# Moving the residual-plus-bias output staging from GpSimd to VectorE, one tile at a time

A Trainium2 kernel in raw Bass, reviewed for correctness before it was run.

## The reference

~~~python
import numpy as np
import jax
import jax.numpy as jnp
def _softmax(x, axis=-1):
    return jax.nn.softmax(x, axis=axis)
def _gelu(x):
    return jax.nn.gelu(x, approximate=True)
def _silu(x):
    return jax.nn.silu(x)
def _sigmoid(x):
    return jax.nn.sigmoid(x)
def _layernorm(x, axis=-1, eps=1e-05):
    m = jnp.mean(x, axis=axis, keepdims=True)
    v = jnp.var(x, axis=axis, keepdims=True)
    return (x - m) / jnp.sqrt(v + eps)
def _scatter_add(tgt, idx, src, axis=0):
    return tgt.at[idx].add(src)
def _segment_sum(src, seg, n):
    return jax.ops.segment_sum(src, seg, n)
kernel_name = 'mk_seq_preln_d1_jaxref_r8_dd3721'
def setup_inputs(seed: int=0):
    np.random.seed(seed)
    _w = jnp.asarray
    def _L0_attn_setup():
        import jax, jax.numpy as jnp
        import numpy as np
        B, L, D_IN, D_OUT, H, WIN = (1, 256, 128, 128, 16, 64)
        D_H = D_OUT // H
        key = jax.random.key(seed)
        ks = jax.random.split(key, 5)
        s = 0.02
        return {'x': jax.random.normal(ks[0], (B, L, D_IN), dtype=jnp.float32), 'Wq': jax.random.normal(ks[1], (D_IN, D_OUT), dtype=jnp.float32) * s, 'Wk': jax.random.normal(ks[2], (D_IN, D_OUT), dtype=jnp.float32) * s, 'Wv': jax.random.normal(ks[3], (D_IN, D_OUT), dtype=jnp.float32) * s, 'Wo': jax.random.normal(ks[4], (D_OUT, D_IN), dtype=jnp.float32) * s}
    _L0_attn_in = _L0_attn_setup()
    def _L0_ffn_setup():
        import jax, jax.numpy as jnp
        import numpy as np
        TOP_K = 2
        CAPACITY_FACTOR = 1.0
        key = jax.random.key(seed)
        ks = jax.random.split(key, 4)
        sl, bs, hs, ffn, E = (256, 8, 128, 512, 8)
        x = jax.random.normal(ks[0], (sl, bs, hs), dtype=jnp.float32)
        w_router = jax.random.normal(ks[1], (hs, E), dtype=jnp.float32) * 0.02
        w1 = jax.random.normal(ks[2], (E, hs, ffn), dtype=jnp.float32) * 0.02
        w2 = jax.random.normal(ks[3], (E, ffn, hs), dtype=jnp.float32) * 0.02
        bias = jnp.zeros((1, 1, hs), dtype=jnp.float32)
        return {'x': x, 'w_router': w_router, 'w1': w1, 'w2': w2, 'bias': bias}
    _L0_ffn_in = _L0_ffn_setup()
    _d = {'L0_attn_x': _L0_attn_in['x'], 'L0_attn_Wq': _L0_attn_in['Wq'], 'L0_attn_Wk': _L0_attn_in['Wk'], 'L0_attn_Wv': _L0_attn_in['Wv'], 'L0_attn_Wo': _L0_attn_in['Wo'], 'L0_ffn_w_router': _L0_ffn_in['w_router'], 'L0_ffn_w1': _L0_ffn_in['w1'], 'L0_ffn_w2': _L0_ffn_in['w2'], 'L0_ffn_bias': _L0_ffn_in['bias']}
    _x0 = _d['L0_attn_x']
    _d['L0_attn_x'] = jax.random.normal(jax.random.fold_in(jax.random.key(seed), 1), (8, 1024, 128), dtype=_x0.dtype)
    del _x0
    return _d
def reference(L0_attn_x, L0_attn_Wq, L0_attn_Wk, L0_attn_Wv, L0_attn_Wo, L0_ffn_w_router, L0_ffn_w1, L0_ffn_w2, L0_ffn_bias):
    def _L0_attn_ref(x, Wq, Wk, Wv, Wo):
        import jax, jax.numpy as jnp
        import numpy as np
        B, L, D_IN, D_OUT, H, WIN = (1, 256, 128, 128, 16, 64)
        D_H = D_OUT // H
        Bx, Lx, _ = x.shape
        W = min(WIN, Lx)
        scale = D_H ** (-0.5)
        def split_heads(t):
            return t.reshape(Bx, Lx, H, D_H).transpose(0, 2, 1, 3)
        q = split_heads(x @ Wq)
        k = split_heads(x @ Wk)
        v = split_heads(x @ Wv)
        offsets = jnp.arange(W) - (W - 1)
        idx = jnp.arange(Lx)[:, None] + offsets[None, :]
        invalid = idx < 0
        idx = jnp.clip(idx, 0, Lx - 1)
        k_win = jnp.take(k, idx, axis=2)
        v_win = jnp.take(v, idx, axis=2)
        scores = jnp.einsum('bhld,bhlwd->bhlw', q, k_win) * scale
        scores = jnp.where(invalid[None, None, :, :], -jnp.inf, scores)
        attn = jax.nn.softmax(scores, axis=-1)
        ctx = jnp.einsum('bhlw,bhlwd->bhld', attn, v_win)
        ctx = ctx.transpose(0, 2, 1, 3).reshape(Bx, Lx, D_OUT)
        return ctx @ Wo
    def _L0_ffn_ref(x, w_router, w1, w2, bias):
        import jax, jax.numpy as jnp
        import numpy as np
        TOP_K = 2
        CAPACITY_FACTOR = 1.0
        sl, bs, hs = x.shape
        E = w_router.shape[1]
        xf = x.reshape(-1, hs)
        T = xf.shape[0]
        capacity = int(CAPACITY_FACTOR * TOP_K * T / E)
        scores = jax.nn.softmax(xf @ w_router, axis=-1)
        expert_weights, top_experts = jax.lax.top_k(scores, TOP_K)
        flat_e = top_experts.reshape(-1)
        flat_w = expert_weights.reshape(-1)
        N = flat_e.shape[0]
        order = jnp.argsort(flat_e, stable=True)
        bin_ids = flat_e[order]
        tpe = jnp.zeros((E,), jnp.int32).at[flat_e].add(1)
        starts = jnp.cumsum(tpe) - tpe
        offsets = jnp.arange(N) - starts[bin_ids]
        valid = offsets < capacity
        slot = jnp.where(valid, bin_ids * capacity + offsets, E * capacity)
        src = order // TOP_K
        xb = jnp.zeros((E * capacity + 1, hs), x.dtype).at[slot].set(xf[src])
        xb = xb[:-1].reshape(E, capacity, hs)
        h = jax.nn.gelu(jnp.einsum('ech,ehf->ecf', xb, w1))
        y = jnp.einsum('ecf,efh->ech', h, w2).reshape(E * capacity, hs)
        yv = jnp.where(valid[:, None], y[jnp.minimum(slot, E * capacity - 1)], 0.0)
        out = jnp.zeros((T, hs), x.dtype).at[src].add(flat_w[order][:, None] * yv)
        return out.reshape(sl, bs, hs) + bias
    x = L0_attn_x
    x = x + _L0_attn_ref(_layernorm(x, axis=-1), L0_attn_Wq, L0_attn_Wk, L0_attn_Wv, L0_attn_Wo)
    x = x + _L0_ffn_ref(_layernorm(x, axis=-1), L0_ffn_w_router, L0_ffn_w1, L0_ffn_w2, L0_ffn_bias)
    return x
_drawn_inputs = setup_inputs
def setup_inputs(seed=0):
    import zlib
    import numpy as np
    out = dict(_drawn_inputs(seed))
    spreads = {'L0_ffn_bias': (0.0, 0.1)}
    factors = {'L0_attn_Wq': 8.0,
     'L0_attn_Wk': 8.0,
     'L0_attn_Wv': 8.0,
     'L0_attn_Wo': 7.971,
     'L0_ffn_w_router': 5.303,
     'L0_ffn_w1': 4.756,
     'L0_ffn_w2': 4.689}
    for name, (base, spread) in spreads.items():
        noise = np.random.default_rng([zlib.crc32(name.encode()), seed]).standard_normal(out[name].shape)
        drawn = base * np.exp(spread * noise) if base else spread * noise
        out[name] = jnp.asarray(drawn.astype(out[name].dtype))
    for name, factor in factors.items():
        out[name] = (out[name] * factor).astype(out[name].dtype)
    return out
~~~

## The kernel before

This version passed the check below.

Parts that the change does not touch are left out, as marked.

~~~python
import concourse.bass as bass
from concourse import mybir
from contextlib import ExitStack
F32 = mybir.dt.float32
F32R = mybir.dt.float32r
BF16 = mybir.dt.bfloat16
I32 = mybir.dt.int32
U32 = mybir.dt.uint32
ALU = mybir.AluOpType
ACT = mybir.ActivationFunctionType
AX = mybir.AxisListType
BATCH, SEQ, D = 8, 1024, 128
H, DH, WIN = 16, 8, 64
E, TOPK, F = 8, 2, 512
T = BATCH * SEQ
CAP = TOPK * T // E
P = 128
NTILE = T // P
TILES = SEQ // P
PAIRS = TILES // 2
NPAIR = NTILE // 2
BLK = WIN
HP = H // 2
QUADS = 4
HQ = H // QUADS
HALF = P // 2
UNIT = 2 * 512
STRIP = 32
ROW = D + E + 1
SPP = CAP // P
NEG = -1.0e30
EPS = 1e-5
MAGIC = float(0x5F3759DF)
LOWEST = -104.0
FC = F // P
START = 2
CHUNKS = SPP // 4
ADDED = 16 * 4 * CHUNKS // 2
LN_STEPS = 15
ROUTE_STEPS = 2 + 10 + 3 + 6
COUNTS_READ = 2 + 10 + 3 + 2
MASKS = 19
LATE = 25
def moe_block_kernel(nc, x, wq, wk, wv, wo, w_router, w1, w2, bias, out):
    ctx = ExitStack()
    with ctx:
        def sb(name, shape, dt=F32):
            return ctx.enter_context(nc.sbuf_tensor(name, shape, dt))
        def ps(name, shape):
            return ctx.enter_context(nc.psum_tensor(name, shape, F32))
        def sem(name):
            return ctx.enter_context(nc.semaphore(name))
        slots_dram = nc.dram_tensor("slots_dram", (E * CAP, ROW), F32, kind="Internal").ap()
# ... lines 54 to 114 left out
        with nc.sbuf_tensor("empty_rows", [P, SPP, ROW], F32) as empty_rows:
# ... lines 116 to 126 left out
        ATT, LOGITS, COUNTS, MAXIMA = 128, 256, 256, 384
# ... lines 128 to 130 left out
        ld_qkv = sem("ld_qkv")
        ld_w = sem("ld_w")
        ld_x = [sem(f"ld_x{i}") for i in range(2)]
        c_pool = sem("c_pool")
# ... lines 135 to 140 left out
        d_groups = sem("d_groups")
        d_init = sem("d_init")
        s_ln = sem("s_ln")
        s_xn = sem("s_xn")
# ... lines 145 to 163 left out
        s_att = sem("s_att")
        s_x2 = sem("s_x2")
        s_xbias = sem("s_xbias")
        s_out = sem("s_out")
        s_xn2 = sem("s_xn2")
        s_xn2T = sem("s_xn2T")
# ... lines 170 to 198 left out
        def _(sp):
            xr = x.rearrange("b (s p) d -> p (b s) d", p=P)
            sp.dma_start(x_sb[:, 0:16, :], xr[:, 0:16, :]).then_inc(ld_x[0], 16)
            for src, dst in ((wq, wq_sb), (wk, wk_sb), (wv, wv_sb)):
                sp.dma_start(dst[:, :], src).then_inc(ld_qkv, 16)
            sp.dma_start(wr_sb[:, :], w_router).then_inc(ld_w, 16)
            sp.wait_ge(s_xn, 1)
            wo4 = wo.rearrange("(j two d) n -> two j d n", two=2, d=DH)
            for two in range(2):
                for j in range(HP):
                    sp.dma_start(wo_sb[(two * HP + j) * DH:(two * HP + j + 1) * DH, :], wo4[two, j]).then_inc(ld_w, 16)
            sp.dma_start(bias_sb[:, :], bias.rearrange("a b d -> (a b) d").to_broadcast([P, D])).then_inc(ld_w, 16)
            sp.dma_start(x_sb[:, 16:NTILE, :], xr[:, 16:NTILE, :]).then_inc(ld_x[1], 16)
            sp.wait_ge(c_pool, LATE)
            for e in range(E):
                sp.dma_start(slots_dram[e * CAP:(e + 1) * CAP, :].rearrange("(p j) w -> p (j w)", p=P),
                             empty_rows[:, :, :].rearrange("p j w -> p (j w)")).then_inc(d_init, 16)
            sp.dma_start(out[T:T + CAP, :].rearrange("(p j) w -> p j w", p=P),
                         empty_rows[:, :, 0:D]).then_inc(d_init, 16)
            out_tiles = out[0:T, :].rearrange("(t p) d -> p t d", p=P)
            def put_out(n):
                sp.wait_ge(s_xbias, n + 1)
                sp.dma_start(out_tiles[:, bass.ds(2 * n, 2), :],
                             xbias[:, bass.ds(n % 2, 1)].rearrange("p o s d -> p (o s) d")).then_inc(s_out, 16)
            def stage(g):
                sp.wait_ge(s_slot, g + 1)
                sp.dma_start(send_rows[:, :, :], rows_sb[:, :, :]).then_inc(s_send, 16)
            def load_weights(e, r):
                sp.dma_start(w1_sb[:, r:r + 1, :], w1_e[:, bass.ds(e, 1), :]).then_inc(ld_e[r], 16)
                sp.dma_start(w2_sb[:, r:r + 1, :, :], w2_e[:, bass.ds(e, 1)]).then_inc(ld_e[r], 16)
            w1_e = w1.rearrange("e h f -> h e f")
            w2_e = w2.rearrange("e (c p) h -> p e c h", p=P)
            def sequence(b, first=False):
                for p in range(PAIRS):
                    if not (first and p == 0):
                        put_out(b * PAIRS + p - 1)
                if not first:
                    stage(b - 1)
            sequence(0, first=True)
            load_weights(0, 0)
            load_weights(1, 1)
            for b in range(1, BATCH):
                sequence(b)
            put_out(NPAIR - 1)
            slots_e = slots_dram.rearrange("(e p j) w -> p e (j w)", e=E, p=P)
            def load_slots(e, r):
                for c in range(CHUNKS):
                    sp.dma_start(xg[:, r:r + 1, 4 * c:4 * c + 4, :].rearrange("p o j w -> p o (j w)"),
                                 slots_e[:, bass.ds(e, 1), 4 * c * ROW:4 * (c + 1) * ROW]).then_inc(ld_g[r][c], 16)
            sp.wait_ge(s_out, 16 * NPAIR)
            sp.wait_ge(d_init, 16 * (E + 1))
            sp.wait_ge(s_scat, 16 * TOPK * NTILE)
            load_slots(0, 0)
            load_slots(1, 1)
            with sp.Fori(1, E // 2) as ee:
                for r in range(2):
                    sp.wait_ge(f_y, CHUNKS * (2 * ee - 1 + r))
                    sp.sem_inc(s_turn_sp, 1)
                    load_weights(2 * ee + r, r)
                    for i in range(2):
                        sp.wait_ge(f_add[i], ADDED * (2 * ee - 1 + r))
                        sp.sem_inc(s_turn_sp, 1)
                    load_slots(2 * ee + r, r)
        @block.gpsimd
        def _(pool):
# ... lines 264 to 288 left out
            pool.wait_ge(c_pool, MASKS)
            def late_constants():
                pool.affine_select(out=before[:, :], in_=before[:, :], compare_op=ALU.is_gt, fill=0.0, base=0,
                                   pattern=[[1, P]], channel_multiplier=-1).then_inc(c_pool, 1)
                pool.memset(empty_rows[:, :, :], 0.0).then_inc(c_pool, 1)
                pool.iota(rows_sb[:, :, ROW - 1].bitcast(I32), pattern=[[P, TILES]], base=-SEQ,
                          channel_multiplier=1).then_inc(c_pool, 1)
                pool.iota(erank[:, :], pattern=[[-1, E]], base=E, channel_multiplier=0,
                          allow_small_or_imprecise_dtypes=True).then_inc(c_pool, 1)
                pool.iota(eslot[:, :], pattern=[[CAP, E]], base=0, channel_multiplier=0,
                          allow_small_or_imprecise_dtypes=True).then_inc(c_pool, 1)
                pool.wait_ge(c_pool, LATE - 1)
                pool.iota(empty_rows[:, :, ROW - 1].bitcast(I32), pattern=[[1, SPP]], base=T,
                          channel_multiplier=SPP).then_inc(c_pool, 1)
            def send(rows, tiles):
                for j in tiles:
                    for k in range(2):
                        pool.indirect_dma_start(
                            out=slots_dram,
                            out_offset=bass.IndirectOffsetOnAxis(ap=slot_id[:, k, j:j + 1].bitcast(U32), axis=0),
                            in_=rows[:, j, :],
                            in_offset=None, bounds_check=E * CAP - 1, oob_is_err=False).then_inc(s_scat, 16)
            def leave(n, early=False):
                pool.wait_ge(s_x2, 2 * n + 2)
                if not early:
                    pool.wait_ge(s_out, 16 * n)
                pool.tensor_tensor(out=xbias[:, bass.ds(n % 2, 1)].rearrange("p o s d -> p (o s) d"),
                                   in0=x_sb[:, bass.ds(2 * n, 2), :],
                                   in1=bias_sb[:, :].unsqueeze(1).to_broadcast([P, 2, D]),
                                   op=ALU.add).then_inc(s_xbias, 1)
            def sends(b, t):
                if t == 1:
                    pool.wait_ge(s_send, START + 16 * (b - 1))
                    pool.sem_inc(s_turn_pool, 1)
                if 1 <= t < 5:
                    send(send_rows, range(2 * t - 2, 2 * t))
                if t == 6:
                    pool.wait_ge(s_scat, 16 * TOPK * TILES * (b - 1))
                    pool.sem_inc(s_sent, 1)
            def slot(b, t, first=False, second=False, last=False):
                g = b * TILES + t
                if t % 2 == 1 and not (first and t == 1):
                    leave(b * PAIRS + (t - 3) // 2, early=first and t < 5)
                if not (first or second):
                    sends(b, t)
            late_constants()
            pool.wait_ge(ld_w, 16 * 18)
            for t in range(TILES):
                slot(0, t, first=True)
            pool.wait_ge(d_init, 16 * (E + 1))
            for t in range(TILES):
                slot(1, t, second=True)
            for b in range(2, BATCH - 1):
                for t in range(TILES):
                    slot(b, t)
            for t in range(TILES):
                slot(BATCH - 1, t, last=True)
            leave(NPAIR - 1)
            pool.wait_ge(s_send, START + 16 * (BATCH - 1))
            pool.sem_inc(s_turn_pool, 1)
            send(send_rows, range(TILES))
            pool.wait_ge(s_scat, 16 * TOPK * TILES * (BATCH - 1))
            pool.sem_inc(s_sent, 1)
            pool.wait_ge(s_slot, BATCH)
            pool.sem_inc(s_turn_pool, 1)
            send(rows_sb, range(TILES))
            def add_results(ee, r):
                for c in range(CHUNKS):
                    pool.wait_ge(f_y_sb, 2 + (2 * ee + r) * CHUNKS + c + 1)
                    pool.sem_inc(s_turn_pool, 1)
                    pool.wait_ge(d_init, 16 * (E + 1))
                    for k in range(4):
                        pool.indirect_dma_start(
                            out=out,
                            out_offset=bass.IndirectOffsetOnAxis(
                                ap=xg[:, r, 4 * c + k, ROW - 1:ROW].bitcast(U32), axis=0),
                            in_=y_sb[:, c % 2, k, :],
                            in_offset=None, bounds_check=T + CAP - 1, oob_is_err=True,
                            compute_op=ALU.add).then_inc(f_add[c % 2], 16)
                pool.wait_ge(f_add[0], ADDED * (2 * ee + r + 1))
                pool.sem_inc(s_turn_pool, 1)
                pool.wait_ge(f_add[1], ADDED * (2 * ee + r + 1))
                pool.sem_inc(f_added, 1)
            pool.wait_ge(s_out, 16 * NPAIR)
            with pool.Fori(0, E // 2) as ee:
                for r in range(2):
                    add_results(ee, r)
        @block.scalar
        def _(act):
            def normed(n):
                b, p = n // PAIRS, n % PAIRS
                act.wait_ge(s_ln, 1 if b == 0 else max(b, 2))
                if n >= 2:
                    act.wait_ge(s_xnT, n - 1)
                for s in range(2):
                    last = nc.scalar.activation(xn[:, p % 2, s, :], x_sb[:, 2 * n + s, :], ACT.Identity,
                                                bias=ln1[:, b % 2, 0, 2 * p + s:2 * p + s + 1],
                                                scale=ln1[:, b % 2, 1, 2 * p + s:2 * p + s + 1])
                last.then_inc(s_xn, 1)
            def normed_again(b, h):
                act.wait_ge(s_ln, b + 2)
                act.wait_ge(s_send, START + 16 * (b - 1))
                for t in range(4 * h, 4 * h + 4):
                    last = nc.scalar.activation(rows_sb[:, t, 0:D], x_sb[:, (b - 1) * TILES + t, :], ACT.Identity,
                                                bias=ln2[:, t:t + 1], scale=rs_y[:, t:t + 1])
                last.then_inc(s_xn2, 1)
# ... lines 395 to 407 left out
            def values(n, p):
# ... lines 409 to 416 left out
                put(low, high, p, 2, 1, 0)
                put(low, high, (p + 1) % PAIRS, 0, 1, 1).then_inc(s_v_sb, 1)
            def exps(g, gp):
                act.wait_ge(s_scoresT, 2 * g + gp + 1)
# ... lines 421 to 431 left out
            def gate_exps(g):
                act.wait_ge(s_shift, g + 1)
                nc.scalar.activation(r_ex[:, :, :], r_sh[:, :, :], ACT.Exp).then_inc(s_rexp, 1)
            def slot(b, t, first=False, last=False):
                g = b * TILES + t
                if t == 5 and not first:
# ... lines 438 to 441 left out
                if not (first and t == 0):
                    weighted_out(g - 1)
                if t % 2 == 0 and (t < 4 or not last):
                    normed_T(b * PAIRS + (t + 4) // 2, (t + 4) // 2 % PAIRS)
                if t % 2 == 1 and (t < 5 or not last):
# ... lines 447 to 484 left out
            def slots_hi(q, c):
                act.wait_ge(f_xT, q + 1)
                nc.scalar.activation(xT_hl[:, c % 2, 0, :], slotsT_ps, ACT.Copy).then_inc(f_xT_hi, 1)
            def experts(ee, last=False):
                for c in range(2 * CHUNKS):
                    q = ee * 2 * CHUNKS + c
# ... lines 491 to 500 left out
        def _(dve):
# ... lines 502 to 509 left out
            def tile_stats(at, tile):
                return nc.vector.bn_stats(stats[:, at, :], x_sb[:, bass.ds(tile, 1), :].rearrange("p o d -> p (o d)"))
            def norms(chain, lo, hi, steps):
                m, v, y, a, d = mean[:, lo:hi], veps[:, lo:hi], rs_y[:, lo:hi], rs_a[:, lo:hi], diff[:, lo:hi]
                for step in steps:
                    chain.wait()
                    if step == 1:
                        nc.vector.tensor_tensor(out=m, in0=stats[:, lo:hi, 1], in1=stats[:, lo:hi, 4], op=ALU.add)
                        nc.vector.tensor_tensor(out=v, in0=stats[:, lo:hi, 2], in1=stats[:, lo:hi, 5], op=ALU.add)
                        chain.mark(nc.vector.tensor_tensor(out=d, in0=stats[:, lo:hi, 1], in1=stats[:, lo:hi, 4],
                                                           op=ALU.subtract))
                    elif step == 2:
                        nc.vector.tensor_scalar(m, m, 0.5, None, ALU.mult)
                        nc.vector.tensor_scalar(v, v, 1.0 / D, EPS, ALU.mult, ALU.add)
                        chain.mark(nc.vector.scalar_tensor_tensor(out=d, in0=d, scalar=0.25, in1=d,
                                                                  op0=ALU.mult, op1=ALU.mult))
                    elif step == 3:
                        chain.mark(nc.vector.tensor_tensor(out=v, in0=v, in1=d, op=ALU.add))
                    elif step == 4:
                        chain.mark(nc.vector.tensor_scalar(rs_i[:, lo:hi], v.bitcast(I32), 1, None,
                                                           ALU.logical_shift_right))
                    elif step == 5:
                        chain.mark(nc.vector.tensor_scalar(y.bitcast(I32), rs_i[:, lo:hi], -1.0, MAGIC, ALU.mult, ALU.add))
                    elif step % 3 == 0:
                        chain.mark(nc.vector.scalar_tensor_tensor(out=a, in0=y, scalar=-0.5, in1=y,
# ... lines 535 to 537 left out
                    else:
                        chain.mark(nc.vector.scalar_tensor_tensor(out=y, in0=a, scalar=1.5, in1=y,
                                                                  op0=ALU.add, op1=ALU.mult))
            def keep_norms(chain, lo, seq):
                chain.wait()
# ... lines 543 to 549 left out
            def shifts(u):
# ... lines 551 to 556 left out
                nc.vector.scalar_tensor_tensor(out=negmax_hl[:, :], in0=negmax_hi[:, :], scalar=lowrow[:, 0:1],
                                               in1=negmax[:, :], op0=ALU.mult, op1=ALU.add).then_inc(d_hl, 1)
                dve.wait_ge(d_hl, u + 1)
                nc.vector.tensor_tensor(out=moving[:, u % 2, :, :],
                                        in0=negmax_hl[:, :].unsqueeze(1).to_broadcast([P, 16, 32]),
                                        in1=blocks[:, :, :],
                                        op=ALU.mult).then_inc(s_moving, 1)
            def normalise(g):
                dve.wait_ge(s_uT, g + 1)
                o = o_ps[:, :].rearrange("p (j c) -> p j c", c=STRIP)
                nc.vector.reciprocal(rden[:, :], o[:, :, 2 * DH]).then_inc(d_rden, 1)
                dve.wait_ge(d_rden, g + 1)
                for par in range(2):
                    q = slice(par * BLK, (par + 1) * BLK)
                    last = nc.vector.tensor_tensor(out=ctx_sb[q, :, par, :].rearrange("p b (j d) -> p b j d", d=DH),
                                                   in0=o[q, :, par * DH:(par + 1) * DH].rearrange("p (b j) d -> p b j d", b=2),
                                                   in1=rden[q, :].rearrange("p (b j) -> p b j", b=2).unsqueeze(3).to_broadcast([BLK, 2, HP, DH]),
                                                   op=ALU.mult)
                last.then_inc(s_ctx, 1)
            def residual(g):
                dve.wait_ge(s_att, g + 1)
                t = x_sb[:, bass.ds(g, 1), :].rearrange("p o d -> p (o d)")
                nc.vector.tensor_tensor(out=t, in0=tail_ps[:, ATT:ATT + D], in1=t, op=ALU.add).then_inc(s_x2, 1)
            def logits(b):
                dve.wait_ge(s_lg, b)
                nc.vector.tensor_copy(logits_sb[:, :, :].rearrange("p t e -> p (t e)"),
                                      tail_ps[:, LOGITS:LOGITS + TILES * E]).then_inc(s_lg_sb, 1)
            def pick(chain, k, part):
                rank = erank[:, :].unsqueeze(1).to_broadcast([P, TILES, E])
                over_e = r_m[:, :].unsqueeze(2).to_broadcast([P, TILES, E])
                chain.wait()
                if part == "others":
                    chain.mark(nc.vector.scalar_tensor_tensor(out=r_pos[:, :, :], in0=r_oh[:, 0, :, :], scalar=-1.0e9,
                                                              in1=r_sh[:, :, :], op0=ALU.mult, op1=ALU.add))
                elif part == "largest":
                    chain.mark(nc.vector.tensor_reduce(r_m[:, :], r_pos[:, :, :], AX.X, ALU.max))
                elif part == "equal":
                    if k == 0:
                        chain.mark(nc.vector.tensor_scalar(r_t[:, :, :], r_sh[:, :, :], 0.0, None, ALU.is_equal))
                    else:
                        chain.mark(nc.vector.tensor_tensor(out=r_t[:, :, :], in0=r_pos[:, :, :], in1=over_e,
                                                           op=ALU.is_equal))
                elif part == "ranks":
                    chain.mark(nc.vector.tensor_tensor(out=r_t[:, :, :], in0=r_t[:, :, :], in1=rank, op=ALU.mult))
                elif part == "first":
# ... lines 602 to 604 left out
            def shift(chain, g, part):
# ... lines 606 to 608 left out
                elif part == 1:
                    chain.wait()
                    chain.mark(nc.vector.tensor_tensor(out=r_sh[:, :, :], in0=lg,
                                                       in1=r_m[:, :].unsqueeze(2).to_broadcast([P, TILES, E]),
                                                       op=ALU.subtract))
                else:
# ... lines 615 to 617 left out
            def gates(chain, g, part):
                if part == 0:
                    chain.wait()
                    nc.vector.tensor_tensor(out=r_sel[:, 0:TILES, :], in0=r_oh[:, 0, :, :], in1=r_oh[:, 1, :, :],
                                            op=ALU.add).then_inc(s_sel, 1)
                elif part == 1:
                    ids = rows_sb[:, :, ROW - 1].bitcast(I32)
                    dve.wait_ge(s_send, START + 16 * g)
                    nc.vector.tensor_scalar(ids, ids, float(SEQ), None, ALU.add)
                    dve.wait_ge(s_rexp, g + 1)
                    chain.mark(nc.vector.tensor_reduce(r_m[:, :], r_ex[:, :, :], AX.X, ALU.add))
                elif part == 2:
                    chain.wait()
                    chain.mark(nc.vector.reciprocal(r_m[:, :], r_m[:, :]))
                else:
                    chain.wait()
                    chain.mark(nc.vector.tensor_tensor(out=rows_sb[:, :, D:D + E], in0=r_ex[:, :, :],
                                                       in1=r_m[:, :].unsqueeze(2).to_broadcast([P, TILES, E]),
                                                       op=ALU.mult))
            def positions(chain, g, part):
                if part == 0:
                    dve.wait_ge(s_pos, g + 1)
                    pos = tail_ps[:, COUNTS:COUNTS + (TILES + 1) * E].rearrange("p (t e) -> p t e", e=E)
                    chain.mark(nc.vector.tensor_tensor(out=r_pos[:, :, :], in0=pos[:, 0:TILES, :],
                                                       in1=r_cnt[:, :].unsqueeze(1).to_broadcast([P, TILES, E]),
                                                       op=ALU.add))
                    chain.wait()
                    chain.mark(nc.vector.tensor_tensor(out=r_cnt[:, :], in0=pos[:, TILES, :], in1=r_cnt[:, :],
                                                       op=ALU.add))
                    return
                chain.wait()
# ... lines 649 to 651 left out
                elif part == 2:
                    chain.mark(nc.vector.tensor_tensor(out=r_pos[:, :, :], in0=r_pos[:, :, :], in1=r_t[:, :, :], op=ALU.add))
                elif part == 3:
                    chain.mark(nc.vector.tensor_tensor(out=r_pos[:, :, :], in0=r_pos[:, :, :],
                                                       in1=eslot[:, :].unsqueeze(1).to_broadcast([P, TILES, E]), op=ALU.add))
                elif part == 4:
                    for k in range(2):
# ... lines 659 to 679 left out
            nc.vector.tensor_reduce(quadmask[:, :], headmask[:, :].rearrange("p (g h) -> p h g", g=QUADS),
                                    AX.X, ALU.add)
            nc.vector.tensor_tensor(out=onehot[:, :], in0=ident[:, 0:BLK], in1=ident[:, BLK:P],
                                    op=ALU.add).then_inc(c_dve, 1)
            for b in range(2):
                half = slice(b * HALF, (b + 1) * HALF)
                nc.vector.tensor_reduce(groups[half, :], ident[half, half].rearrange("p (s h c) -> p h c s", s=2, h=2)[:, b, :, :],
                                        AX.X, ALU.max).then_inc(d_groups, 1)
            dve.wait_ge(d_groups, 2)
            nc.vector.tensor_copy(blocks[:, :, :], groups[:, :].unsqueeze(2).to_broadcast([P, 16, 32]))
            nc.vector.tensor_reduce(lowrow[:, :], ident[:, :].rearrange("p (b h c) -> p h b c", b=2, h=2)[:, 1, :, :], AX.XY,
                                    ALU.add, negate=True)
            nc.vector.memset(ones[:, :], 1.0)
            nc.vector.memset(ctx_sb[:, :, :, :], 0.0)
            nc.vector.tensor_tensor(out=fold[:, :], in0=ident[:, 0:BLK], in1=ident[:, BLK:P], op=ALU.add)
            nc.vector.memset(v_sb[:, :, :, :, 2 * DH:], 1.0)
            nc.vector.memset(r_sel[:, TILES, :], 0.0)
            nc.vector.memset(v_sb[0:BLK, 0, 0, :, 0:2 * DH], 0.0)
            nc.vector.memset(r_cnt[:, :], 0.0).then_inc(c_dve, 1)
            part_max(0)
            shifts(0)
            def gap(b, t, half, chain, first):
                g = b * TILES + t
                if half == 1 and not (first and t < 2):
                    dve.wait_ge(s_x2, g - 1)
                    done = tile_stats((t - 2) % TILES, g - 2)
                    if t == 1:
                        chain.mark(done)
                if first and t < 2:
                    if t == 1 and half == 0:
                        dve.wait_ge(ld_x[1], 16)
                    for i in range(4 * half, 4 * half + 4):
                        done = tile_stats(t * TILES + i, (1 + t) * TILES + i)
                    if t == 1 and half == 1:
                        chain.mark(done)
                elif t < 2 and half == 0 and b + 2 < BATCH:
                    tile_stats(TILES + 6 + t, (b + 2) * TILES + 6 + t)
                elif t >= 2 and half == 1 and b + 3 < BATCH:
                    tile_stats(TILES + t - 2, (b + 3) * TILES + t - 2)
            def fill(b, t, half, chain, route, old_route, first=False):
                ahead = b + 2 < BATCH
                hi = 2 * TILES if ahead else TILES
                if (t, half) == (2, 0):
                    if not first:
                        dve.wait_ge(s_xn2, 2 * (b - 1))
                    norms(chain, 0, hi, range(1, 4))
                if (t, half) == (2, 1):
                    norms(chain, 0, hi, range(4, 9))
                if (t, half) == (3, 0):
                    norms(chain, 0, hi, range(9, LN_STEPS))
                    done = None
                    if first:
                        done = keep_norms(chain, 0, 1)
                    if ahead:
                        dve.wait_ge(s_xn, b * PAIRS + PAIRS)
                        done = keep_norms(chain, TILES, b)
                    if not first:
# ... lines 737 to 760 left out
                if b > 1 and (t, half) == (0, 1):
                    for part in range(4, 6):
                        positions(old_route, b - 2, part)
            def slot(b, t, chain, route, old_route, first=False, last=False):
                g = b * TILES + t
                ahead = t + 1 < TILES or not last
                part_max(2 * g + 1)
                gap(b, t, 0, chain, first)
# ... lines 769 to 781 left out
                if ahead:
                    shifts(2 * g + 2)
                fill(b, t, 1, chain, route, old_route, first)
            def sequence(b, old_route, first=False, last=False):
                chain = Chain(d_ln, LN_STEPS * (b + 1))
                route = Chain(d_route, ROUTE_STEPS * (b - 1))
                for t in range(TILES):
                    slot(b, t, chain, route, old_route, first, last)
                assert chain.steps == LN_STEPS
                assert old_route is None or old_route.steps == ROUTE_STEPS
                return None if first else route
            old_route = None
            for b in range(BATCH):
                old_route = sequence(b, old_route, first=(b == 0), last=(b == BATCH - 1))
            chain = Chain(d_ln, LN_STEPS * (BATCH + 1))
            route = Chain(d_route, ROUTE_STEPS * (BATCH - 1))
            residual(NTILE - 2)
            normalise(NTILE - 1)
            dve.wait_ge(s_x2, NTILE - 1)
            tile_stats(TILES - 2, NTILE - 2)
            residual(NTILE - 1)
            for part in range(6):
                positions(old_route, BATCH - 2, part)
            dve.wait_ge(s_x2, NTILE)
            chain.mark(tile_stats(TILES - 1, NTILE - 1))
            dve.wait_ge(s_xn2, 2 * (BATCH - 1))
            norms(chain, 0, TILES, range(1, LN_STEPS))
            chain.wait()
            dve.wait_ge(s_send, START + 16 * (BATCH - 1))
            for t in range(TILES):
                last = nc.vector.tensor_scalar(rows_sb[:, t, 0:D], x_sb[:, NTILE - TILES + t, :], mean[:, t:t + 1],
                                               rs_y[:, t:t + 1], ALU.subtract, ALU.mult)
                if t % 4 == 3:
                    last.then_inc(s_xn2, 1)
            logits(BATCH)
            dve.wait_ge(s_lg_sb, BATCH)
            for part in range(3):
                shift(route, BATCH - 1, part)
            for part in ("equal", "ranks", "first", "mark"):
                pick(route, 0, part)
            for part in ("others", "largest", "equal", "ranks", "first", "mark"):
                pick(route, 1, part)
            for part in range(4):
                gates(route, BATCH - 1, part)
            for part in range(6):
                positions(route, BATCH - 1, part)
            def split_weights(e, r):
# ... lines 829 to 838 left out
            def gated(ee, q, c):
# ... lines 840 to 843 left out
                else:
                    dve.wait_ge(f_add[c % 2], 16 * 4 * (ee * CHUNKS + c // 2))
                gate = xg[:, r, (c % CHUNKS) * 4:(c % CHUNKS) * 4 + 4, bass.ds(D + 2 * ee + r, 1)]
                nc.vector.tensor_tensor(out=y_sb[:, c % 2, :, :],
                                        in0=y_ps[c % 2][:, :].rearrange("p (k d) -> p k d", k=4),
                                        in1=gate.to_broadcast([P, 4, D]), op=ALU.mult).then_inc(f_y_sb, 1)
            def experts(ee, last=False, first=False):
                for c in range(2 * CHUNKS):
                    q = ee * 2 * CHUNKS + c
# ... lines 853 to 871 left out
        def _(pe):
# ... lines 873 to 888 left out
            def fill(t, gp):
                for b in range(2):
                    half = slice(b * HALF, (b + 1) * HALF)
                    if t == 0:
                        for blk in range(2):
                            mm(sT_ps[:, gp, b, blk * 2 * P:(blk + 1) * 2 * P], window[half, blk, :],
                               onehot[half, :].unsqueeze(1).to_broadcast([HALF, HQ, BLK]),
                               start=(blk == 0), stop=True, skip_group_check=(blk > 0))
                    else:
                        mm(sT_ps[:, gp, b, :], window[half, 1, :],
                           onehot[half, :].unsqueeze(1).to_broadcast([HALF, 2 * HQ, BLK]), start=True, stop=True)
                for blk in range(2):
                    at = (2 * t + blk) * BLK
# ... lines 902 to 955 left out
            def counts(g):
                pe.wait_ge(s_sel, g + 1)
                sel = r_sel[:, :, :].rearrange("p t e -> p (t e)")
                W = (TILES + 1) * E
# ... lines 960 to 963 left out
                return last
            def slot(b, t, first=False, last=False):
                g = b * TILES + t
                ahead = t + 1 < TILES or not last
# ... lines 968 to 986 left out
                if left:
                    pe.wait_ge(s_x2, g - 1)
                    if t == 6 and not first:
                        pe.wait_ge(s_lg_sb, b)
# ... lines 991 to 994 left out
                if ahead:
                    if t % 2 == 1:
                        pe.wait_ge(s_k_sb, b * PAIRS + (t + 1) // 2 + 1)
                    fill((t + 1) % TILES, 0)
                if t == 5 and not first:
# ... lines 1000 to 1002 left out
                if t % 2 == 0:
                    pe.wait_ge(s_v_sb, b * PAIRS + t // 2 + 1)
                if done:
                    pe.wait_ge(s_u, g)
# ... lines 1007 to 1046 left out
            maxima_T(0)
            pe.wait_ge(ld_w, 16 * 18)
            for t in range(TILES):
                slot(0, t, first=True)
            pe.wait_ge(c_pool, LATE)
            for b in range(1, BATCH):
                for t in range(TILES):
                    slot(b, t, last=(b == BATCH - 1))
            pe.wait_ge(s_exp, 2 * NTILE)
            weighted(TILES - 1, 1)
            pe.wait_ge(s_ctxT_sb, NTILE - 1)
            counts(BATCH - 2).then_inc(s_pos, 1)
            project(NTILE - 2)
            pe.wait_ge(s_ctx, NTILE - 1)
            weighted_T(NTILE - 1)
            pe.wait_ge(s_x2, NTILE - 1)
            context_T(NTILE - 1)
            pe.wait_ge(s_ctxT_sb, NTILE)
            project(NTILE - 1)
            normed_again_T(BATCH, 0, proj_ps)
# ... lines 1067 to 1070 left out
            PARTS = ((0, 0), (0, 1), (1, 0))
# ... lines 1072 to 1089 left out
            def results(q, c):
# ... lines 1091 to 1097 left out
                last.then_inc(f_y, 1)
            def experts(ee, first=False, last=False):
                for c in range(2 * CHUNKS):
                    q = ee * 2 * CHUNKS + c
# ... lines 1102 to 1110 left out
                if last:
                    results(E * CHUNKS - 1, 2 * CHUNKS - 1)
            pe.wait_ge(s_u, NTILE)
            pe.wait_ge(s_exp, 2 * NTILE)
            pe.wait_ge(s_xn2T_sb, 2 * BATCH)
            slots_T(0, 0)
# ... lines 1117 to 1120 left out
_INS = ["L0_attn_x", "L0_attn_Wq", "L0_attn_Wk", "L0_attn_Wv", "L0_attn_Wo", "L0_ffn_w_router",
        "L0_ffn_w1", "L0_ffn_w2", "L0_ffn_bias"]
def kernel(**inputs):
# ... lines 1124 to 1129 left out
    for name in _INS:
        a = _np.ascontiguousarray(inputs[name])
        arrays[f"in_{name}"] = a
        args.append(nc.dram_tensor(f"in_{name}", a.shape, _mybir.dt.from_np(a.dtype), kind="ExternalInput").ap())
    out = nc.dram_tensor("out_0", (T + CAP, D), _mybir.dt.float32, kind="ExternalOutput").ap()
# ... lines 1135 to 1138 left out
~~~

## The change

The change takes the `xbias = x2 + bias` additions off GpSimd and runs them on VectorE, right after each tile's layer-norm statistics. GpSimd is then left with only its constants, the scatters and the final accumulations. Each tile adds one to `s_xbias`, so the store of a pair waits for `2 * n + 2`. The two-slot `xbias` buffer is used fully: a pair waits only for the store made two pairs earlier.

~~~diff
--- before.py
+++ after.py
@@ -216,9 +216,9 @@
             sp.dma_start(out[T:T + CAP, :].rearrange("(p j) w -> p j w", p=P),
                          empty_rows[:, :, 0:D]).then_inc(d_init, 16)
             out_tiles = out[0:T, :].rearrange("(t p) d -> p t d", p=P)
             def put_out(n):
-                sp.wait_ge(s_xbias, n + 1)
+                sp.wait_ge(s_xbias, 2 * n + 2)
                 sp.dma_start(out_tiles[:, bass.ds(2 * n, 2), :],
                              xbias[:, bass.ds(n % 2, 1)].rearrange("p o s d -> p (o s) d")).then_inc(s_out, 16)
             def stage(g):
                 sp.wait_ge(s_slot, g + 1)
@@ -307,16 +307,8 @@
                             out=slots_dram,
                             out_offset=bass.IndirectOffsetOnAxis(ap=slot_id[:, k, j:j + 1].bitcast(U32), axis=0),
                             in_=rows[:, j, :],
                             in_offset=None, bounds_check=E * CAP - 1, oob_is_err=False).then_inc(s_scat, 16)
-            def leave(n, early=False):
-                pool.wait_ge(s_x2, 2 * n + 2)
-                if not early:
-                    pool.wait_ge(s_out, 16 * n)
-                pool.tensor_tensor(out=xbias[:, bass.ds(n % 2, 1)].rearrange("p o s d -> p (o s) d"),
-                                   in0=x_sb[:, bass.ds(2 * n, 2), :],
-                                   in1=bias_sb[:, :].unsqueeze(1).to_broadcast([P, 2, D]),
-                                   op=ALU.add).then_inc(s_xbias, 1)
             def sends(b, t):
                 if t == 1:
                     pool.wait_ge(s_send, START + 16 * (b - 1))
                     pool.sem_inc(s_turn_pool, 1)
@@ -324,27 +316,13 @@
                     send(send_rows, range(2 * t - 2, 2 * t))
                 if t == 6:
                     pool.wait_ge(s_scat, 16 * TOPK * TILES * (b - 1))
                     pool.sem_inc(s_sent, 1)
-            def slot(b, t, first=False, second=False, last=False):
-                g = b * TILES + t
-                if t % 2 == 1 and not (first and t == 1):
-                    leave(b * PAIRS + (t - 3) // 2, early=first and t < 5)
-                if not (first or second):
+            late_constants()
+            pool.wait_ge(d_init, 16 * (E + 1))
+            for b in range(2, BATCH):
+                for t in range(TILES):
                     sends(b, t)
-            late_constants()
-            pool.wait_ge(ld_w, 16 * 18)
-            for t in range(TILES):
-                slot(0, t, first=True)
-            pool.wait_ge(d_init, 16 * (E + 1))
-            for t in range(TILES):
-                slot(1, t, second=True)
-            for b in range(2, BATCH - 1):
-                for t in range(TILES):
-                    slot(b, t)
-            for t in range(TILES):
-                slot(BATCH - 1, t, last=True)
-            leave(NPAIR - 1)
             pool.wait_ge(s_send, START + 16 * (BATCH - 1))
             pool.sem_inc(s_turn_pool, 1)
             send(send_rows, range(TILES))
             pool.wait_ge(s_scat, 16 * TOPK * TILES * (BATCH - 1))
@@ -576,8 +554,14 @@
             def residual(g):
                 dve.wait_ge(s_att, g + 1)
                 t = x_sb[:, bass.ds(g, 1), :].rearrange("p o d -> p (o d)")
                 nc.vector.tensor_tensor(out=t, in0=tail_ps[:, ATT:ATT + D], in1=t, op=ALU.add).then_inc(s_x2, 1)
+            def leave(g):
+                n = g // 2
+                if g % 2 == 0 and n >= 2:
+                    dve.wait_ge(s_out, 16 * (n - 1))
+                nc.vector.tensor_tensor(out=xbias[:, n % 2, g % 2, :], in0=x_sb[:, g, :], in1=bias_sb[:, :],
+                                        op=ALU.add).then_inc(s_xbias, 1)
             def logits(b):
                 dve.wait_ge(s_lg, b)
                 nc.vector.tensor_copy(logits_sb[:, :, :].rearrange("p t e -> p (t e)"),
                                       tail_ps[:, LOGITS:LOGITS + TILES * E]).then_inc(s_lg_sb, 1)
@@ -704,11 +688,13 @@
                     dve.wait_ge(s_x2, g - 1)
                     done = tile_stats((t - 2) % TILES, g - 2)
                     if t == 1:
                         chain.mark(done)
+                    leave(g - 2)
                 if first and t < 2:
                     if t == 1 and half == 0:
                         dve.wait_ge(ld_x[1], 16)
+                        dve.wait_ge(ld_w, 16 * 18)
                     for i in range(4 * half, 4 * half + 4):
                         done = tile_stats(t * TILES + i, (1 + t) * TILES + i)
                     if t == 1 and half == 1:
                         chain.mark(done)
@@ -799,12 +785,14 @@
             normalise(NTILE - 1)
             dve.wait_ge(s_x2, NTILE - 1)
             tile_stats(TILES - 2, NTILE - 2)
             residual(NTILE - 1)
+            leave(NTILE - 2)
             for part in range(6):
                 positions(old_route, BATCH - 2, part)
             dve.wait_ge(s_x2, NTILE)
             chain.mark(tile_stats(TILES - 1, NTILE - 1))
+            leave(NTILE - 1)
             dve.wait_ge(s_xn2, 2 * (BATCH - 1))
             norms(chain, 0, TILES, range(1, LN_STEPS))
             chain.wait()
             dve.wait_ge(s_send, START + 16 * (BATCH - 1))
~~~

## The check

The check is the build for the chip, then a run in the instruction-level simulator with its race detector on. The run must end, and the outputs must be finite and agree with the reference within bounds. The ways it can end:

A. it passes
B. a data race: two accesses to the same memory (SBUF, PSUM or DRAM) that nothing orders, a PSUM bank conflict among them
C. a semaphore race: a wait that different increments can meet, or an increment or clear that is not ordered with a wait and can change what the wait sees
D. deadlock or hang: instructions wait on each other for ever, whether the build finds the cycle, the simulator stops, or the run times out
E. NaN or inf turns up in an output or on the way
F. wrong values: finite, but they differ from the reference by more than the check allows
G. a read of memory that was never written or still holds another tile's data, or an access out of bounds
H. the build refuses the kernel: no space, an operand or instruction that the hardware rules do not allow, or a check of the builder such as low-precision accumulation
I. the chip stops the program with an error

## The review, before the run

**Reuse of `xbias` against the stores (highest risk).** VectorE writes slot `n % 2`, and an SP store reads it. The order comes from `if g % 2 == 0 and n >= 2: dve.wait_ge(s_out, 16 * (n - 1))`. Every store adds 16 to the single semaphore `s_out`.

The old code waited for `16 * n` before pair `n`, which means all earlier stores had finished. No later store could exist then, so the wait had only one way to be met. The new wait asks for `n - 1` stores while `n` may have been issued.

- Take `n = 2`. `leave(3)` runs in slot 5 and brings `s_xbias` to 4.
- `put_out(1)` needs `2 * 1 + 2 = 4`, so SP may issue store 1 then. SP does not wait for store 0 first.
- `leave(4)` runs in slot 6 and waits for `s_out >= 16`. It must mean that store 0 has finished reading `xbias[:, 0]`.
- Store 1 can supply those 16 increments, or a mixture can, such as 9 from store 0 and 7 from store 1.

The Trainium skill, page "DMA: Bandwidth & Descriptors", says that completion is not FIFO per issuing engine, and that two DMAs in flight on one semaphore can meet a count early. The same shape recurs for every later pair.

Store `n - 1` needs `s_xbias` only up to `leave(2n - 1)`, which precedes the wait. Nothing orders its increment after the wait, or after store `n - 2`. Elapsed time probably favours store 0, but no line of code enforces that.

The rest of the kernel avoids this pattern. `ld_x` is split in two, `f_add[c % 2]` has one semaphore per buffer, and `ld_g[r][c]` has one per chunk.

**Counts of `s_xbias`.** Batch 0 calls `leave` for tiles 0–5. Batches 1–7 reach tile 61, and the tail adds 62 and 63. That is 64 increments, and `put_out(31)` waits for 64. Safe.

**Reading `x_sb` after the in-place residual.** `dve.wait_ge(s_x2, g - 1)` precedes `leave(g - 2)`, and the tail waits for `NTILE - 1` and then `NTILE`. Safe.

**`bias_sb`.** VectorE waits for `ld_w` at `16 * 18`, all 18 loads, in slot 1. The first `leave` is in slot 2. SP issues all but the first of these loads after `s_xn >= 1`, which does not depend on that VectorE wait. Safe.

**Deadlock.** `stage(b-1)` holds SP until `s_slot >= b`, which VectorE reaches in batch b+1 at (0,1).
- `leave(8b+6)`, before that point, needs stores through `4b+1`, already ahead of the stage on SP.
- `leave(8b+8)` needs `4b+2`, also ahead of it.
- `leave(8b+10)` needs `4b+3`, and by then the stage has been released.
- In the tail, `leave(62)` needs store 29, and `stage(6)` comes only after `put_out(30)`.

There is no cycle.

**GpSimd.** `sends` still covers batches 2–7 with 16 scatters each, and `s_scat` waits for the full count at `t == 6`. `d_init` is still waited for at the full `16 * (E + 1)` before the first scatter. `s_send` orders the staged rows and slot ids. Losing the `s_x2` waits removes no ordering that the shown code relies on.

**Output tensor.** SP and GpSimd both wait for `s_out` at `16 * NPAIR` before the expert phase, so the accumulations follow every store. Safe.

**Shapes and numerics.** `xbias[:, n % 2, g % 2, :]`, `x_sb[:, g, :]` and `bias_sb[:, :]` are all `[P, D]` views. It is the same addition on another engine.

**Least trust:** the wait `16 * (n - 1)` on the shared `s_out`. A detector that treats stores on one queue as finishing in order would accept it.

Chances: A 0.22, B 0.06, C 0.66, D 0.02, E 0.005, F 0.01, G 0.01, H 0.01, I 0.005.

Forecast: C

## The result

The version failed with a semaphore race.

~~~text
SemaphoreRace: DVE (I-2709) waits for semaphore $137 s_out >= 16, which can be met by SP (I-87) (incremented it to 16) and also by SP (I-89) (incremented it to 32): on hardware the wait may pass after either.
~~~

## The repair

A later version passed the same check. Against the failing version:

~~~diff
--- before.py
+++ after.py
@@ -551,20 +551,20 @@
                                                    in1=rden[q, :].rearrange("p (b j) -> p b j", b=2).unsqueeze(3).to_broadcast([BLK, 2, HP, DH]),
                                                    op=ALU.mult)
                 last.then_inc(s_ctx, 1)
             def residual(g):
                 dve.wait_ge(s_att, g + 1)
                 t = x_sb[:, bass.ds(g, 1), :].rearrange("p o d -> p (o d)")
                 nc.vector.tensor_tensor(out=t, in0=tail_ps[:, ATT:ATT + D], in1=t, op=ALU.add).then_inc(s_x2, 1)
             def leave(g):
                 n = g // 2
-                if g % 2 == 0 and n >= 2:
-                    dve.wait_ge(s_out, 16 * (n - 1))
+                if g % 2 == 0 and n >= 1:
+                    dve.wait_ge(s_out, 16 * n)
                 nc.vector.tensor_tensor(out=xbias[:, n % 2, g % 2, :], in0=x_sb[:, g, :], in1=bias_sb[:, :],
                                         op=ALU.add).then_inc(s_xbias, 1)
             def logits(b):
                 dve.wait_ge(s_lg, b)
                 nc.vector.tensor_copy(logits_sb[:, :, :].rearrange("p t e -> p (t e)"),
                                       tail_ps[:, LOGITS:LOGITS + TILES * E]).then_inc(s_lg_sb, 1)
             def pick(chain, k, part):
                 rank = erank[:, :].unsqueeze(1).to_broadcast([P, TILES, E])
                 over_e = r_m[:, :].unsqueeze(2).to_broadcast([P, TILES, E])
~~~

## Why

**The fault.** Three lines make it together. `leave` waits with `dve.wait_ge(s_out, 16 * (n - 1))`. `put_out` ends every store with `.then_inc(s_out, 16)` on that one semaphore. SP issues store n once `sp.wait_ge(s_xbias, 2 * n + 2)` has passed, without waiting for the store before it to finish.

**Order of events.** A threshold of 16 means n = 2, and the `g % 2 == 0` test makes that `leave(4)`.

1. VectorE runs `leave(0)` to `leave(3)` with no wait on `s_out`, because n is below 2. `s_xbias` reaches 4.
2. `put_out(0)` needs 2 and `put_out(1)` needs 4, so SP may issue both stores. They are SP's first two increments of `s_out`, to 16 and to 32, which fits I-87 and I-89 in the message.
3. VectorE reaches `leave(4)`, which rewrites `xbias[:, 0, 0, :]`. It waits for 16, meaning that store 0 has finished reading that slot.

Up to 32 increments can arrive from two stores, and 16 of them open the wait. The count therefore does not say which store has finished. The tool reports exactly this: `s_out >= 16` can be met by I-87 and also by I-89. The same gap exists for every n from 2 to 31, because `leave(2n - 1)` precedes the wait and releases store n - 1. The message names only the wait at 16.

The earlier GpSimd code waited for `16 * n`. Moving the addition to VectorE is not the fault. The fault is the threshold lowered by one store, which lets a second store be in flight on the counter.

**The repair.** The line that cures it is `dve.wait_ge(s_out, 16 * n)`. Before `leave(2n)`, SP can have issued only stores 0 to n - 1, since `put_out(n)` needs `s_xbias` at 2n + 2 and so needs `leave(2n)` and `leave(2n + 1)`. At most 16n increments can exist, and the wait needs all of them. For n = 2 it needs 32, and store 2 needs `s_xbias` at 6, which comes after the wait. Slot 0 is then certainly free.

This is a real cure, because it removes the ambiguity instead of hiding it. The price is that pair n also waits for store n - 1, whose slot it does not touch, so the second slot no longer overlaps an addition with the previous store.

The change from `n >= 2` to `n >= 1` makes `leave(2)` wait for store 0. By the counting above, 16n at n = 2 would be unambiguous without it, so it seems unnecessary for this race (not run). The new `s_xbias` thresholds, the `ld_w` wait on VectorE and the removed GpSimd loop stayed as they were in the passing version, so none of them caused the failure.

A repair that keeps the overlap would give each slot its own semaphore and wait on the slot's own count, `16 * (n // 2)`. The final waits at `16 * NPAIR` would be split to match (not run).

**Not settled.** No run shows whether store 0 was in fact still reading when the wait opened, nor what the lost overlap costs in time.

## On a chip

It could do harm: if some DMA engines finish both stores while others still read store 0, the count can reach 16 and VectorE can overwrite `xbias[:, 0, 0, :]`, so parts of tile 0's output rows could carry tile 4's data. The Trainium skill, page "DMA: Bandwidth & Descriptors", reports stale data on trn2 from two in-flight DMAs sharing a semaphore. The `s_xbias` wait of store 0 can be met after `leave(1)`, three slots before `leave(4)`, but SP issues that store behind its nine `d_init` DMAs. How often the overlap would occur is not known, and no chip run is shown.

## The review in hindsight

The review forecast C and named the wait that the tool reported. The deciding step was "Take `n = 2`": it showed that `s_xbias` is 4 before `leave(4)`, that store 1 is therefore free to go, and that two stores feed a wait for 16.

One statement is loose: "Store 1 can supply those 16 increments, or a mixture can". Both stores have an outermost dimension of 128 on both sides, so by the DMA page each uses all 16 engines, and an engine's increment lands only after its earlier writes. On the chip, 16 increments from store 1 alone would imply that store 0's writes had landed. The dangerous case is the mixture, such as the 9 and 7 that the review gave. The tool's message counts the increment of I-89 as able to meet the wait, so the forecast is unaffected.

## What to carry to other kernels

When a wait on a DMA semaphore is relaxed to gain overlap, count how many DMAs on that semaphore can have been issued before the wait passes. If the total they can add exceeds the threshold, the wait may pass before the intended transfer has finished, unless something else orders those transfers. Either wait for everything that can have been issued so far, as this repair does, or give each buffer slot its own semaphore and repeat the count for that semaphore.
